# A change to a kernel

A Trainium2 kernel in Tile for eight cores. Each change is traced through the code before it is run; then its result is given, and at the end why.

## The reference

~~~python
import numpy as np
import jax
import jax.numpy as jnp
def _softmax(x, axis=-1):
    return jax.nn.softmax(x, axis=axis)
def _gelu(x):
    return jax.nn.gelu(x, approximate=True)
def _silu(x):
    return jax.nn.silu(x)
def _sigmoid(x):
    return jax.nn.sigmoid(x)
def _layernorm(x, axis=-1, eps=1e-05):
    m = jnp.mean(x, axis=axis, keepdims=True)
    v = jnp.var(x, axis=axis, keepdims=True)
    return (x - m) / jnp.sqrt(v + eps)
def _scatter_add(tgt, idx, src, axis=0):
    return tgt.at[idx].add(src)
def _segment_sum(src, seg, n):
    return jax.ops.segment_sum(src, seg, n)
kernel_name = 'mk_conv_preact_d1_conv_nhwc512_r2_c3d0ce'
def setup_float32(seed: int=0):
    np.random.seed(seed)
    _w = jnp.asarray
    def _rec_inputs():
        import jax
        import jax.numpy as jnp
        _gk = jax.random.key(0)
        x = -0.0003957 + 1 * jax.random.normal(jax.random.fold_in(_gk, 1), (8, 56, 56, 256), jnp.float32)
        return x
    x = _rec_inputs()
    def _L0_conv_setup():
        import jax, jax.numpy as jnp
        import numpy as np
        DIM = 256
        HEADS = 8
        HEAD_DIM = DIM // HEADS
        N_WIN = 7
        TOPK = 4
        SCALE = DIM ** (-0.5)
        def _grid2seq(t, rs):
            B, C, H, W = t.shape
            rh, rw = (H // rs[0], W // rs[1])
            t = t.reshape(B, HEADS, HEAD_DIM, rh, rs[0], rw, rs[1])
            t = t.transpose(0, 1, 3, 5, 4, 6, 2)
            return (t.reshape(B, HEADS, rh * rw, rs[0] * rs[1], HEAD_DIM), rh, rw)
        def _seq2grid(t, rh, rw, rs):
            B, m, nreg, _, d = t.shape
            t = t.reshape(B, m, rh, rw, rs[0], rs[1], d)
            t = t.transpose(0, 1, 6, 2, 4, 3, 5)
            return t.reshape(B, m * d, rh * rs[0], rw * rs[1])
        key = jax.random.key(0)
        ks = jax.random.split(key, 7)
        B, H, W = (8, 56, 56)
        x = jax.random.normal(ks[0], (B, H, W, DIM), dtype=jnp.float32)
        qkv_w = jax.random.normal(ks[1], (3 * DIM, DIM), dtype=jnp.float32) * DIM ** (-0.5)
        qkv_b = jnp.zeros((3 * DIM,), dtype=jnp.float32)
        lepe_w = jax.random.normal(ks[2], (DIM, 1, 3, 3), dtype=jnp.float32) * 0.1
        lepe_b = jnp.zeros((DIM,), dtype=jnp.float32)
        out_w = jax.random.normal(ks[3], (DIM, DIM), dtype=jnp.float32) * DIM ** (-0.5)
        out_b = jnp.zeros((DIM,), dtype=jnp.float32)
        return {'x': x, 'qkv_w': qkv_w, 'qkv_b': qkv_b, 'lepe_w': lepe_w, 'lepe_b': lepe_b, 'out_w': out_w, 'out_b': out_b}
    _L0_conv_all = _L0_conv_setup()
    _L0_conv_in = {k: v for k, v in _L0_conv_all.items() if k in ('qkv_w', 'qkv_b', 'lepe_w', 'lepe_b', 'out_w', 'out_b')}
    del _L0_conv_all
    return {'x': x, 'L0_conv_qkv_w': _L0_conv_in['qkv_w'], 'L0_conv_qkv_b': _L0_conv_in['qkv_b'], 'L0_conv_lepe_w': _L0_conv_in['lepe_w'], 'L0_conv_lepe_b': _L0_conv_in['lepe_b'], 'L0_conv_out_w': _L0_conv_in['out_w'], 'L0_conv_out_b': _L0_conv_in['out_b']}
def reference_float32(x, L0_conv_qkv_w, L0_conv_qkv_b, L0_conv_lepe_w, L0_conv_lepe_b, L0_conv_out_w, L0_conv_out_b):
    import jax
    import jax.numpy as jnp
    def _L0_conv_ref(x, qkv_w, qkv_b, lepe_w, lepe_b, out_w, out_b):
        import jax, jax.numpy as jnp
        import numpy as np
        DIM = 256
        HEADS = 8
        HEAD_DIM = DIM // HEADS
        N_WIN = 7
        TOPK = 4
        SCALE = DIM ** (-0.5)
        def _grid2seq(t, rs):
            B, C, H, W = t.shape
            rh, rw = (H // rs[0], W // rs[1])
            t = t.reshape(B, HEADS, HEAD_DIM, rh, rs[0], rw, rs[1])
            t = t.transpose(0, 1, 3, 5, 4, 6, 2)
            return (t.reshape(B, HEADS, rh * rw, rs[0] * rs[1], HEAD_DIM), rh, rw)
        def _seq2grid(t, rh, rw, rs):
            B, m, nreg, _, d = t.shape
            t = t.reshape(B, m, rh, rw, rs[0], rs[1], d)
            t = t.transpose(0, 1, 6, 2, 4, 3, 5)
            return t.reshape(B, m * d, rh * rs[0], rw * rs[1])
        xc = x.transpose(0, 3, 1, 2)
        N, C, H, W = xc.shape
        rs = (H // N_WIN, W // N_WIN)
        qkv = jnp.einsum('nchw,oc->nohw', xc, qkv_w) + qkv_b[None, :, None, None]
        q, k, v = jnp.split(qkv, 3, axis=1)
        def pool(t):
            t = t.reshape(N, C, N_WIN, rs[0], N_WIN, rs[1])
            return t.mean(axis=(3, 5))
        q_r = jax.lax.stop_gradient(pool(q)).transpose(0, 2, 3, 1).reshape(N, N_WIN * N_WIN, C)
        k_r = jax.lax.stop_gradient(pool(k)).reshape(N, C, N_WIN * N_WIN)
        a_r = q_r @ k_r
        _, idx_r = jax.lax.top_k(a_r, TOPK)
        idx_r = jnp.broadcast_to(idx_r[:, None], (N, HEADS, N_WIN * N_WIN, TOPK))
        qs, rh, rw = _grid2seq(q, rs)
        ks_, _, _ = _grid2seq(k, rs)
        vs, _, _ = _grid2seq(v, rs)
        bsz, nh, kv_nreg, kv_rsz, hd = ks_.shape
        q_nreg = qs.shape[2]
        idx = idx_r[:, :, :, :, None, None]
        key_g = jnp.take_along_axis(ks_[:, :, None], idx, axis=3)
        val_g = jnp.take_along_axis(vs[:, :, None], idx, axis=3)
        key_g = key_g.reshape(bsz, nh, q_nreg, TOPK * kv_rsz, hd)
        val_g = val_g.reshape(bsz, nh, q_nreg, TOPK * kv_rsz, hd)
        attn = jnp.einsum('bhnqd,bhnkd->bhnqk', qs * SCALE, key_g)
        attn = jax.nn.softmax(attn, axis=-1)
        out = jnp.einsum('bhnqk,bhnkd->bhnqd', attn, val_g)
        out = _seq2grid(out, rh, rw, rs)
        lepe = jax.lax.conv_general_dilated(v, lepe_w, window_strides=(1, 1), padding='SAME', feature_group_count=DIM, dimension_numbers=('NCHW', 'OIHW', 'NCHW'))
        lepe = lepe + lepe_b[None, :, None, None]
        out = out + lepe
        out = jnp.einsum('nchw,oc->nohw', out, out_w) + out_b[None, :, None, None]
        return out.transpose(0, 2, 3, 1)
    def _gn(v, G=32, eps=1e-05):
        B_, H_, W_, C_ = v.shape
        g = v.reshape(B_, H_, W_, G, C_ // G)
        m = jnp.mean(g, axis=(1, 2, 4), keepdims=True)
        s = jnp.var(g, axis=(1, 2, 4), keepdims=True)
        return ((g - m) / jnp.sqrt(s + eps)).reshape(v.shape)
    def _ln_c(v, eps=1e-06):
        m = jnp.mean(v, axis=-1, keepdims=True)
        s = jnp.var(v, axis=-1, keepdims=True)
        return (v - m) / jnp.sqrt(s + eps)
    def _ln_t(v, eps=1e-05):
        m = jnp.mean(v, axis=-1, keepdims=True)
        s = jnp.var(v, axis=-1, keepdims=True)
        return (v - m) / jnp.sqrt(s + eps)
    def _to_tokens(v):
        B_, H_, W_, C_ = v.shape
        return v.reshape(B_, H_ * W_, C_)
    def _from_tokens(t, like):
        return t.reshape(like.shape)
    x = x + _L0_conv_ref(_gn(x), L0_conv_qkv_w, L0_conv_qkv_b, L0_conv_lepe_w, L0_conv_lepe_b, L0_conv_out_w, L0_conv_out_b)
    return x
_drawn_inputs = setup_float32
def setup_float32(seed=0):
    import zlib
    import numpy as np
    out = dict(_drawn_inputs(seed))
    spreads = {'L0_conv_qkv_b': (0.0, 0.1), 'L0_conv_lepe_b': (0.0, 0.1), 'L0_conv_out_b': (0.0, 0.1)}
    factors = {}
    for name, (base, spread) in spreads.items():
        noise = np.random.default_rng([zlib.crc32(name.encode()), seed]).standard_normal(out[name].shape)
        drawn = base * np.exp(spread * noise) if base else spread * noise
        out[name] = jnp.asarray(drawn.astype(out[name].dtype))
    for name, factor in factors.items():
        out[name] = (out[name] * factor).astype(out[name].dtype)
    return out
def setup_inputs():
    return {k: jnp.asarray(v).astype(jnp.bfloat16) for k, v in setup_float32(0).items()}
def reference(**inputs):
    out = reference_float32(**{k: v.astype(jnp.float32) for k, v in inputs.items()})
    return jax.tree.map(lambda v: v.astype(jnp.bfloat16), out)
~~~

## The kernel

This version passes the check below.

~~~python
from contextlib import ExitStack
import numpy as np
import ml_dtypes
import concourse.bass as bass
from concourse import mybir
from concourse.libnrt import PhysicalAddress, logical_to_physical_core_id, get_dma_mask_from_physical
bf = mybir.dt.bfloat16
f32 = mybir.dt.float32
i32 = mybir.dt.int32
u32 = mybir.dt.uint32
ET = mybir.EngineType
AF = mybir.ActivationFunctionType
ALU = mybir.AluOpType
AX = mybir.AxisListType
REC = 388
def input_shard_spec():
    return {"x": (("core_a", "core_b", "hbm"), None, None, None)}
def kernel(tc, ins, outs):
    nc = tc.nc
    PE, V, A, G, SP = nc.tensor, nc.vector, nc.scalar, nc.gpsimd, nc.sync
    x = ins["x"]
    qkv_w, qkv_b = ins["L0_conv_qkv_w"], ins["L0_conv_qkv_b"]
    lepe_w, lepe_b = ins["L0_conv_lepe_w"], ins["L0_conv_lepe_b"]
    out_w, out_b = ins["L0_conv_out_w"], ins["L0_conv_out_b"]
    out = outs[0]
    outf = out[:, :, :, :].rearrange("b h w c -> b (h w) c")
    cb = np.zeros((128, 128 + 8 + 128 + 32), np.float32)
    for c in range(96):
        cb[c, 264 + c % 32] = 1.0
    cb[:, :128] = np.eye(128)
    for p in range(112):
        cb[p, 128 + (p % 14) // 2] = 1.0 / 64
    cb[:, 136:264] = 1.0
    cf = np.zeros((128, 258), np.float32)
    for p in range(128):
        cf[p, (p // 8) * 8:(p // 8) * 8 + 8] = 1.0 / 8
    cf[:, 128:256] = np.eye(128)
    for p in range(128):
        cf[p, 256 + (p // 32) % 2] = 1.0
    cb_d = nc.inline_tensor(cb.astype(ml_dtypes.bfloat16), name="cb_const")
    cf_d = nc.inline_tensor(cf, name="cf_const")
    with tc.sbuf_pool(name="sb", bufs=1) as p, tc.tile_pool(name="dr", bufs=1, space=bass.MemoryType.DRAM) as dp, ExitStack() as es:
        pro = es.enter_context(ExitStack())
        pp0 = pro.enter_context(tc.psum_pool(name="ps0", bufs=1))
        banks = [pp0.tile([128, 512], f32, name=f"B{i}")[:] for i in range(8)]
        S, O, M = [], [], []
        VD = dp.tile([2, 128, 3364], bf, name="VD")
        cbt = p.tile([128, 296], bf, name="cbt")
        cft = p.tile([128, 258], f32, name="cft")
        x_sb = [p.tile([112, 4, 256], bf, name=f"x{s}") for s in range(7)]
        w_sb = p.tile([128, 6, 256], bf, name="w_sb")
        wo_sb = p.tile([128, 2, 256], bf, name="wo_sb")
        brow = p.tile([1, 1280], bf, name="brow")
        lwx = p.tile([96, 8, 3], bf, name="lwx")
        R = [dp.tile([8, 448, 256], bf, name=f"R{s}") for s in range(7)]
        xf = x[:, :, :, :].rearrange("b h w c -> (b h w) c")
        A.dma_start(out=cbt[:], in_=cb_d[:, :])
        for s in range(7):
            SP.dma_start(out=x_sb[s][:], in_=xf[448 * s:448 * s + 448, :].rearrange("(p t) c -> p t c", t=4))
        A.dma_start(out=brow[0:1, 1024:1280], in_=out_b[:].unsqueeze(0))
        A.dma_start(out=w_sb[:], in_=qkv_w[:, :].rearrange("(k p) c -> p k c", p=128))
        A.dma_start(out=cft[:], in_=cf_d[:, :])
        A.dma_start(out=wo_sb[:], in_=out_w[:, :].rearrange("(k p) c -> p k c", p=128))
        SP.dma_start(out=brow[0:1, 0:256], in_=qkv_b[0:256].unsqueeze(0))
        for e in range(2):
            SP.dma_start(out=brow[0:1, 512 + 128 * e:640 + 128 * e].rearrange("o (k d) -> o k d", d=32),
                         in_=qkv_b[512:768].unsqueeze(0).rearrange("o (k e d) -> o e k d", k=4, e=2)[:, e])
            SP.dma_start(out=brow[0:1, 768 + 128 * e:896 + 128 * e].rearrange("o (k d) -> o k d", d=32),
                         in_=lepe_b[:].unsqueeze(0).rearrange("o (k e d) -> o e k d", k=4, e=2)[:, e])
        lwn = p.tile([32, 8, 9], bf, name="lwn")
        SP.dma_start(out=lwn[:], in_=lepe_w[:, :, :, :].rearrange("(k c) o a b -> c k (o a b)", c=32))
        I = cbt[:, 0:128]
        ones = cbt[:, 136:264]
        A.preload_act_table_set("natural_log_exp_and_others")
        with tc.collective(replica_groups=[list(range(8))], shared_outs=[r[:] for r in R], sems=7) as cc, tc.manual_schedule():
            mm = PE.matmul
            xT = [p.tile([128, 2, 448], bf, name=f"xT{s}") for s in range(7)]
            KV = p.tile([128, 49, REC], bf, name="KV")
            VTp = p.tile([128, 2, 58, 58], bf, name="VTp")
            for r in (0, 57):
                G.memset(VTp[:, :, r, :], 0.0)
                G.memset(VTp[:, :, 1:57, r], 0.0)
            XL = [p.tile([96, 2, 4, 580], bf, name=f"XL{i}") for i in range(2)]
            KVo = KV[:, :, 256:388].rearrange("p r (k e) -> p r k e", e=33)
            for k in range(4):
                G.memset(KVo[:, :, k, 32], 1.0)
            WT = p.tile([128, 2, 768], bf, name="WT")
            WTf = p.tile([128, 2, 512], f32, name="WTf")
            WoT = p.tile([128, 2, 256], bf, name="WoT")
            WTs = p.tile([128, 2, 768], bf, name="WTs")
            ob_b = p.tile([128, 256], f32, name="ob_b")
            xb = [p.tile([112, 4, 256], f32, name=f"xb{s}") for s in range(7)]
            wz = p.tile([128, 512], bf, name="wz")
            V.memset(wz[:], 0.0)
            def warm(n, b=6):
                for _ in range(n):
                    mm(banks[b][:, 0:512], wz[:, 0:128], wz[:], start=True, stop=True)
            def wt_part(h):
                bk = [banks[6], banks[7]]
                for k in range(6):
                    b = bk[0][:, k * 128:k * 128 + 128] if k < 4 else bk[1][:, (k - 4) * 128 + 256:(k - 4) * 128 + 384]
                    mm(b, w_sb[:, k, h * 128:h * 128 + 128], I, start=True, stop=True)
                V.tensor_copy(WT[:, h, 0:512], bk[0][:, 0:512])
                A.copy(WT[:, h, 512:768].rearrange("p (e k d) -> p e k d", e=2, k=4),
                       bk[1][:, 256:512].rearrange("p (k e d) -> p e k d", k=4, e=2))
                G.tensor_copy(WTf[:, h, :], WT[:, h, 0:512])
            epst = p.tile([128, 1], f32, name="epst")
            G.memset(epst[:], 1e-5)
            warm(9)
            mm(banks[7][:, 0:256], ones[0:1, :], brow[0:1, 1024:1280], start=True, stop=True)
            A.copy(ob_b[:], banks[7][:, 0:256])
            pooled = p.tile([128, 2, 49], f32, name="pooled")
            pbank = banks[7]
            for s in range(7):
                for h in range(2):
                    tb = banks[(2 * s + h) % 4]
                    tv = tb[:, 0:448].rearrange("p (r i k t) -> p t i r k", r=7, i=8, k=2, t=4)
                    for t in range(4):
                        lh = x_sb[s][:, t, h * 128:h * 128 + 128]
                        mm(tv[:, t], lh, I[0:112, 0:112], start=True, stop=True)
                        mm(pbank[:, h * 49 + s * 7:h * 49 + s * 7 + 7], lh, cbt[0:112, 128:135],
                           start=(t == 0), stop=(t == 3))
                        mm(banks[4 + h][:, 0:128], lh, lh, start=(s == 0 and t == 0), stop=(s == 6 and t == 3))
                    if h == 0:
                        A.copy(xT[s][:, h, :], tb[:, 0:448])
                    else:
                        V.tensor_copy(xT[s][:, h, :], tb[:, 0:448])
                G.tensor_tensor(xb[s][:], x_sb[s][:], ob_b[0:112, :].unsqueeze(1).to_broadcast([112, 4, 256]), ALU.add)
                if s in (3, 4):
                    wt_part(s - 3)
            wop = p.tile([128, 2, 2, 128], bf, name="wop")
            for k in range(2):
                for e in range(2):
                    G.tensor_copy(wop[:, k, e].rearrange("p (b d) -> p b d", d=32),
                                  wo_sb[:, k, :].rearrange("p (b e d) -> p e b d", b=4, e=2)[:, e])
            st = p.tile([128, 2, 2], f32, name="st")
            V.tensor_copy(pooled[:], pbank[:, 0:98].rearrange("p (h r) -> p h r", h=2))
            V.reduce_sum(st[:, 0, :], pooled[:], axis=AX.X)
            dg = p.tile([128, 128], f32, name="dgscr")
            for h in range(2):
                V.scalar_tensor_tensor(dg[:], banks[4 + h][:, 0:128], 1.0, cft[:, 128:256], ALU.mult, ALU.mult,
                                       accum_out=st[:, 1, h:h + 1])
            b0, b1 = banks[6], banks[7]
            bq_ap = [brow[0:1, 0:128], brow[0:1, 128:256]]
            bv_ap = [brow[0:1, 512 + 128 * e:640 + 128 * e] for e in range(2)]
            bl_ap = [brow[0:1, 768 + 128 * e:896 + 128 * e] for e in range(2)]
            for i in range(6):
                mm(b0[:, 300 + i:301 + i], (bq_ap + bv_ap + bl_ap)[i], ones[0:1, 0:1], start=True, stop=True)
            warm(2, 0)
            mm(b0[:, 0:4], cft[:, 0:128], st[:].rearrange("p a h -> p (a h)"), start=True, stop=True)
            warm(6, 0)
            mean = p.tile([128, 2], f32, name="mean")
            msq = p.tile([128, 2], f32, name="msq")
            var = p.tile([128, 2], f32, name="var")
            rstd = p.tile([128, 2], f32, name="rstd")
            V.tensor_scalar(mean[:], b0[:, 0:2], 1.0 / 49, None, ALU.mult)
            V.tensor_tensor(msq[:], mean[:], mean[:], ALU.mult)
            V.scalar_tensor_tensor(var[:], b0[:, 2:4], 1.0 / 3136, msq[:], ALU.mult, ALU.subtract)
            V.tensor_scalar(var[:], var[:], 0.0, None, ALU.max)
            A.activation(rstd[:], var[:], AF.Ln, bias=epst[:])
            A.activation(rstd[:], rstd[:], AF.Exp, scale=-0.5)
            y = p.tile([128, 2, 49], f32, name="y")
            for h in range(2):
                V.tensor_scalar(WTs[:, h, 256:512], WT[:, h, 256:512], rstd[:, h:h + 1], None, ALU.mult)
            for h in range(2):
                V.tensor_scalar(y[:, h, :], pooled[:, h, :], mean[:, h:h + 1], rstd[:, h:h + 1], ALU.subtract, ALU.mult)
            bcol = p.tile([128, 6], f32, name="bcol")
            V.tensor_copy(bcol[:], b0[:, 300:306])
            for lo, hi in ((512, 768), (0, 256)):
                for h in range(2):
                    V.tensor_scalar(WTs[:, h, lo:hi], WT[:, h, lo:hi], rstd[:, h:h + 1], None, ALU.mult)
            mhl = p.tile([128, 2, 2], bf, name="mhl")
            V.tensor_copy(mhl[:, :, 0], mean[:])
            V.tensor_tensor(mhl[:, :, 1], mean[:], mhl[:, :, 0], ALU.subtract)
            WTs_v = WTs[:, :, 512:768].rearrange("p h (e c) -> p h e c", e=2)
            load = {"A": 0.0, "V": 0.0}
            def on_act(cols):
                ca, cv = (61 + cols) / 1.2, (65 + cols) / 0.96
                if load["A"] + ca <= load["V"] + cv:
                    load["A"] += ca
                    return True
                load["V"] += cv
                return False
            nb = [0]
            def bank():
                b = banks[nb[0] % 6]
                nb[0] += 1
                return b
            def kproj(s):
                for f in range(2):
                    b = bank()
                    for h in range(2):
                        mm(b[:, 0:448], WTs[:, h, 256 + f * 128:384 + f * 128], xT[s][:, h, :], start=(h == 0), stop=(h == 1))
                    for e in range(2):
                        o = KV[:, s * 7:s * 7 + 7, f * 128 + e * 64:f * 128 + e * 64 + 64]
                        i = b[:, 0:448].rearrange("p (r q) -> p r q", q=64)
                        if on_act(448):
                            A.activation(o, i, AF.Copy, scale=cft[:, 256 + e:257 + e])
                        else:
                            V.tensor_scalar(o, i, cft[:, 256 + e:257 + e], None, ALU.mult)
            def vproj(r0):
                n = min(4, 49 - r0)
                b = bank()
                for r in range(r0, r0 + n):
                    s, j = divmod(r, 7)
                    for h in range(2):
                        for e in range(2):
                            mm(b[64 * e:64 * e + 64, (r - r0) * 128:(r - r0) * 128 + 128],
                               xT[s][:, h, j * 64:j * 64 + 64], WTs_v[:, h, e], start=(h == 0), stop=(h == 1))
                o = KVo[:, r0:r0 + n, :, 0:32]
                i = b[:, 0:n * 128].rearrange("p (r k d) -> p r k d", k=4, d=32)
                if on_act(n * 128):
                    A.copy(o, i)
                else:
                    V.tensor_copy(o, i)
            qr = p.tile([128, 2, 49], f32, name="qr")
            kr_ = p.tile([128, 2, 49], f32, name="kr_")
            kproj(0)
            for f in range(2):
                for half, c0 in ((0, 0), (1, 256)):
                    for h in range(2):
                        mm(b1[:, (half * 2 + f) * 49:(half * 2 + f) * 49 + 49],
                           WTf[:, h, c0 + f * 128:c0 + f * 128 + 128], y[:, h, :], start=(h == 0), stop=(h == 1))
            for f in range(2):
                V.tensor_scalar(qr[:, f, :], b1[:, f * 49:f * 49 + 49], bcol[:, f:f + 1], None, ALU.add)
            V.tensor_copy(kr_[:], b1[:, 98:196].rearrange("p (f r) -> p f r", f=2))
            load["V"] += 900
            kproj(1)
            for f in range(2):
                mm(b1[0:49, 256:305], qr[:, f, :], kr_[:, f, :], start=(f == 0), stop=(f == 1))
            ar = p.tile([49, 49], f32, name="ar")
            mx = p.tile([49, 8], f32, name="mx")
            mi = p.tile([49, 8], u32, name="mi")
            mib = p.tile([49, 4], bf, name="mib")
            iexp = p.tile([49, 49, 4], bf, name="iexp")
            ix = p.tile([1, 196], i32, name="ix")
            V.tensor_copy(ar[:], b1[0:49, 256:305])
            V.max(out=mx[:], in_=ar[:])
            V.max_index(mi[:], mx[:], ar[:])
            V.tensor_copy(mib[:], mi[:, 0:4])
            V.tensor_tensor(iexp[:], I[0:49, 0:49].unsqueeze(2).to_broadcast([49, 49, 4]),
                            mib[:].unsqueeze(1).to_broadcast([49, 49, 4]), ALU.mult)
            load["V"] += 1400
            for i in range(4):
                for h in range(2):
                    lh = WTs[:, h, i * 128:i * 128 + 128] if i < 2 else WTs_v[:, h, i - 2]
                    mm(b0[:, 320 + 2 * i:322 + 2 * i], lh, mhl[:, h, :], start=(h == 0), stop=(h == 1))
            beff = p.tile([128, 4], f32, name="beff")
            bL = p.tile([128, 2], f32, name="bL")
            bt = p.tile([128, 4], f32, name="bt")
            V.reduce_sum(bt[:], b0[:, 320:328].rearrange("p (i c) -> p i c", c=2), axis=AX.X)
            V.tensor_tensor(beff[:], bcol[:, 0:4], bt[:], ALU.subtract)
            V.tensor_tensor(bL[:], beff[:, 2:4], bcol[:, 4:6], ALU.add)
            kproj(2)
            kproj(3)
            mm(b1[0:1, 308:504], ones[0:49, 0:1], iexp[:].rearrange("p r k -> p (r k)"), start=True, stop=True)
            V.tensor_scalar(ix[:], b1[0:1, 308:504], float(REC // 2), None, ALU.mult)
            for s in range(4, 7):
                kproj(s)
            for r0 in range(0, 49, 4):
                vproj(r0)
            dgl = p.tile([96, 24, 32], bf, name="dgl")
            for dx in range(3):
                V.tensor_copy(lwx[32 * dx:32 * dx + 32], lwn[:].rearrange("p k (a b) -> p b k a", b=3)[:, dx])
            def late_consts():
                V.tensor_tensor(dgl[:], cbt[0:96, 264:296].unsqueeze(1).to_broadcast([96, 24, 32]),
                                lwx[:].rearrange("p k a -> p (k a)").unsqueeze(2).to_broadcast([96, 24, 32]), ALU.mult)
                bo = mbank()
                for e in range(2):
                    for k in range(2):
                        mm(bo[:, e * 256 + k * 128:e * 256 + k * 128 + 128], wop[:, k, e], I, start=True, stop=True)
                V.tensor_copy(WoT[:], bo[:, 0:512].rearrange("p (e o) -> p e o", e=2))
            NST, NPT = 4, 3
            stg = [p.tile([128, 4, REC], bf, name=f"stg{i}") for i in range(NST)]
            PT = [p.tile([128, 1024], bf, name=f"PT{i}") for i in range(NPT)]
            Q = [p.tile([128, 2, 448], bf, name=f"Q{i}") for i in range(2)]
            On = [p.tile([128, 4, 2, 128], bf, name=f"On{i}") for i in range(2)]
            OL = [p.tile([128, 2, 448], bf, name=f"OL{i}") for i in range(2)]
            rc = [p.tile([128, 7, 8], f32, name=f"rc{i}") for i in range(7)]
            ost = [p.tile([112, 4, 256], bf, name=f"ost{s}") for s in range(4)]
            KV32 = KV[:].rearrange("p r c -> p (r c)").bitcast(f32)
            regs = {}
            def gather(n):
                s, j = divmod(n, 7)
                if j == 0:
                    _, vals = nc.values_load_multi_w_load_instructions(
                        ix[0:1, s * 28:s * 28 + 28], engines=[ET.Pool], min_val=0, max_val=48 * (REC // 2),
                        skip_runtime_bounds_check_because="indices come from max_index over 49 columns")
                    regs[s] = vals
                for k in range(4):
                    v = regs[s][j * 4 + k]
                    G.tensor_copy(stg[n % NST][:, k, :].bitcast(f32), KV32[:, bass.ds(v, REC // 2)])
            def scores(n):
                s, j = divmod(n, 7)
                t, st_ = S[n % 2], stg[n % NST]
                for k in range(4):
                    for f in range(2):
                        for b in range(2):
                            mm(t[:, b, f * 256 + k * 64:f * 256 + k * 64 + 64],
                               st_[64 * b:64 * b + 64, k, f * 128:f * 128 + 128],
                               Q[s % 2][64 * b:64 * b + 64, f, j * 64:j * 64 + 64], start=True, stop=True,
                               tile_position=(64 * b, 0))
            def expo(n):
                A.activation(PT[n % NPT][:].rearrange("p (k b q) -> p b k q", b=2, q=64),
                             S[n % 2][:].rearrange("p b (k q) -> p b k q", q=64), AF.Exp, scale=0.0625)
            def av(n):
                s, j = divmod(n, 7)
                for f in range(2):
                    for k in range(4):
                        for e in range(2):
                            mm(O[0][:, e, f * 66:f * 66 + 66],
                               PT[n % NPT][64 * e:64 * e + 64, (f * 4 + k) * 128:(f * 4 + k) * 128 + 128],
                               stg[n % NST][64 * e:64 * e + 64, k, 256 + f * 66:322 + f * 66],
                               start=(k == 0), stop=(k == 3), tile_position=(64 * e, 0))
                q, rp = divmod(j, 2)
                Ov = O[0][:, :, 0:132].rearrange("p e (f b d) -> p e f b d", f=2, b=2)
                V.reciprocal(rc[s][:, j, :].rearrange("p (e k) -> p e k", e=2), O[0][:, :, 0:132].rearrange("p e (k d) -> p e k d", d=33)[:, :, :, 32])
                r_ = rc[s][:, j, :].rearrange("p (e f b) -> p e f b", e=2, f=2)
                for b in range(2):
                    P_ = slice(64 * b, 64 * b + 64)
                    V.tensor_tensor(On[s % 2][64 * rp:64 * rp + 64, q].rearrange("p e (f b d) -> p e f b d", f=2, b=2)[:, :, :, b],
                                    Ov[P_, :, :, b, 0:32], r_[P_, :, :, b].unsqueeze(3).to_broadcast([64, 2, 2, 32]), ALU.mult)
            mi_ = [0]
            def mbank():
                if not M:
                    return bank()
                mi_[0] += 1
                return M[mi_[0] % 2]
            def qproj(s, f, fin=None):
                b = mbank()
                for h in range(2):
                    mm(b[:, 0:448], WTs[:, h, f * 128:f * 128 + 128], xT[s][:, h, :], start=(h == 0), stop=(h == 1))
                V.tensor_scalar(Q[s % 2][:, f, :], b[:, 0:448], beff[:, f:f + 1], None, ALU.add)
            def vdump(s):
                a, b = (0 if s == 0 else 464 * s + 58), (3364 if s == 6 else 464 * s + 522)
                SP.dma_start(out=VD[:, :, a:b].rearrange("e c x -> c e x"),
                             in_=VTp[:].rearrange("p e r w -> p e (r w)")[:, :, a:b])
            def vt(s, e):
                b = mbank()
                for h in range(2):
                    mm(b[:, 0:448], WTs_v[:, h, e], xT[s][:, h, :].rearrange("p (r i j) -> p i r j", r=7, i=8),
                       start=(h == 0), stop=(h == 1))
                V.tensor_scalar(VTp[:, e, 1 + 8 * s:9 + 8 * s, 1:57], b[:, 0:448].rearrange("p (i w) -> p i w", i=8),
                                beff[:, 2 + e:3 + e], None, ALU.add)
                if e == 1:
                    vdump(s)
            Lb = {}
            def shift(s):
                for dx in range(3):
                    SP.dma_start(out=XL[s % 2][32 * dx:32 * dx + 32, :, :, 0:578].rearrange("p e g x -> p (e g) x"),
                                 in_=VD[:, :, 464 * s + dx:464 * s + dx + 578].rearrange("e (g c) x -> c (e g) x", c=32))
            def lepe(s, e):
                Lb[s, e] = mbank()
                for a in range(3):
                    for g in range(4):
                        mm(Lb[s, e][32 * g:32 * g + 32, 0:448].rearrange("p (i w) -> p i w", i=8),
                           dgl[:, (2 * g + e) * 3 + a, :],
                           XL[s % 2][:, e, g, :].rearrange("p (r w) -> p r w", w=58)[:, a:a + 8, 0:56],
                           start=(a == 0), stop=(a == 2), tile_position=(0, 32 * g))
            def ot(s, e):
                L = Lb[s, e]
                for q in range(4):
                    if q < 3:
                        o = L[:, 0:448].rearrange("p (i r j) -> p r i j", i=8, r=7)[:, 2 * q:2 * q + 2]
                        mm(o, On[s % 2][:, q, e, :], I, start=False, stop=True, skip_group_check=True)
                    else:
                        o = L[:, 0:448].rearrange("p (i r j) -> p r i j", i=8, r=7)[:, 6]
                        mm(o, On[s % 2][0:64, q, e, :], I[0:64, 0:64], start=False, stop=True, skip_group_check=True)
                V.tensor_scalar(OL[s % 2][:, e, :], L[:, 0:448], bL[:, e:e + 1], None, ALU.add)
            def proj(s, tp):
                b = mbank()
                for t in range(2):
                    for e in range(2):
                        mm(b[0:112, t * 256:t * 256 + 256], OL[s % 2][:, e, :].rearrange("p (w t) -> p t w", t=4)[:, 2 * tp + t],
                           WoT[:, e, :], start=(e == 0), stop=(e == 1))
                V.tensor_tensor(ost[s % 4][:, 2 * tp:2 * tp + 2, :], b[0:112, 0:512].rearrange("p (t c) -> p t c", t=2),
                                xb[s][:, 2 * tp:2 * tp + 2, :], ALU.add)
            def send(s):
                for arm in tc.SwitchCoreId([ET.Pool, ET.SP], n=128):
                    rank = arm.logical % 8
                    base = arm.logical - rank
                    dst = logical_to_physical_core_id(base, arm.node_id_4, trn_type="TRN2")
                    mask = get_dma_mask_from_physical(arm.pa.phys, dst)
                    pa = PhysicalAddress.from_phys(dst, node_id=arm.node_id_4)
                    if rank != 0:
                        cc.remote_dma(R[s][rank].rearrange("(p t) c -> p t c", t=4), ost[s % 4][:], remote_sem=cc.sems[s],
                                      pid=pa.pnc, routing_id=pa.rid, dma_engine_mask=mask)
                    else:
                        if s == 0:
                            cc.wait_entry_barrier(synchronizes=[r[:] for r in R])
                        n = 0
                        for r in range(1, 8):
                            ph = logical_to_physical_core_id(base + r, arm.node_id_4, trn_type="TRN2")
                            n += bin(get_dma_mask_from_physical(ph, dst)).count("1")
                        cc.wait_inc(cc.sems[s], n, acquire=[R[s][:]])
                        SP.dma_start(out=outf[1:8, 448 * s:448 * s + 448, :].rearrange("r (p t) c -> p r (t c)", p=16),
                                     in_=R[s][1:8].rearrange("r (p t) c -> p r (t c)", p=16))
            def own(s):
                SP.dma_start(out=outf[0, 448 * s:448 * s + 448, :].rearrange("(p t) c -> p t c", t=4), in_=ost[s % 4][:])
            def pieces(s):
                L = []
                add = lambda c, f, *a: L.append((c, f, a))
                if s > 0:
                    for e in range(2):
                        add(750, lepe, s - 1, e)
                        add(250, ot, s - 1, e)
                    for tp in range(2):
                        add(440, proj, s - 1, tp)
                    add(0, own, s - 1)
                    add(0, send, s - 1)
                if s < 6:
                    for f in range(2):
                        add(380, qproj, s + 1, f)
                if s + 2 < 7:
                    for e in range(2):
                        add(380, vt, s + 2, e)
                if s == 6:
                    for e in range(2):
                        add(750, lepe, 6, e)
                return L
            for f in range(2):
                qproj(0, f)
            gather(0)
            gather(1)
            gather(2)
            for s in range(2):
                for e in range(2):
                    vt(s, e)
            late_consts()
            pro.close()
            pp = es.enter_context(tc.psum_pool(name="ps", bufs=1))
            S.extend(pp.tile([128, 2, 512], f32, name=f"S{i}") for i in range(2))
            O.append(pp.tile([128, 2, 512], f32, name="O"))
            M.extend(pp.tile([128, 512], f32, name=f"M{i}") for i in range(2))
            scores(0)
            for n in range(49):
                s, j = divmod(n, 7)
                if j == 0:
                    work = pieces(s)
                    shift(s)
                    tot = sum(c for c, _, _ in work)
                    done = 0.0
                expo(n)
                if n + 1 < 49 and j < 6:
                    scores(n + 1)
                if n > 0:
                    av(n - 1)
                if n + 3 < 49:
                    gather(n + 3)
                while work and (done < tot * (j + 1) / 7 - 1 or j == 6):
                    c, f, a = work.pop(0)
                    f(*a)
                    done += c
                if n + 1 < 49 and j == 6:
                    scores(n + 1)
            av(48)
            for e in range(2):
                ot(6, e)
            for tp in range(2):
                proj(6, tp)
            own(6)
            send(6)
~~~

## The check

Each version is built for the chip and then run in the instruction-level simulator with its race detector on. The run must end, and the outputs must be finite and agree with the reference within bounds. A version can fail by a data race, a semaphore race, a deadlock, NaN or inf, wrong values, a read of memory that it has not written, or a refusal by the build. The simulator fills memory that was never written with NaN and refuses most reads of bytes that still belong to an earlier tile. Tile gives a tile its slot at its first write; tiles of one tag take their slots in the order in which the code first writes them, while other ready work may be reordered; a deadlock over slots is found when the kernel is built.

## Change 1, to the kernel above

~~~diff
--- before.py
+++ after.py
@@ -344,6 +344,8 @@
                                 beff[:, 2 + e:3 + e], None, ALU.add)
                 if e == 1:
                     vdump(s)
+                    if s > 0:
+                        shift(s - 1)
             Lb = {}
             def shift(s):
                 for dx in range(3):
@@ -393,8 +395,8 @@
                             ph = logical_to_physical_core_id(base + r, arm.node_id_4, trn_type="TRN2")
                             n += bin(get_dma_mask_from_physical(ph, dst)).count("1")
                         cc.wait_inc(cc.sems[s], n, acquire=[R[s][:]])
-                        SP.dma_start(out=outf[1:8, 448 * s:448 * s + 448, :].rearrange("r (p t) c -> p r (t c)", p=16),
-                                     in_=R[s][1:8].rearrange("r (p t) c -> p r (t c)", p=16))
+                        for r in range(1, 8):
+                            SP.dma_start(out=outf[r, 448 * s:448 * s + 448, :], in_=R[s][r])
             def own(s):
                 SP.dma_start(out=outf[0, 448 * s:448 * s + 448, :].rearrange("(p t) c -> p t c", t=4), in_=ost[s % 4][:])
             def pieces(s):
@@ -414,6 +416,8 @@
                 if s + 2 < 7:
                     for e in range(2):
                         add(380, vt, s + 2, e)
+                if s == 5:
+                    add(0, shift, 6)
                 if s == 6:
                     for e in range(2):
                         add(750, lepe, 6, e)
@@ -437,7 +441,6 @@
                 s, j = divmod(n, 7)
                 if j == 0:
                     work = pieces(s)
-                    shift(s)
                     tot = sum(c for c, _, _ in work)
                     done = 0.0
                 expo(n)
~~~

### Trace

1. Hunks in order.
 - `vdump(s)` in `vt(s, 1)` is followed by `shift(s - 1)` when s > 0. It touches `VD` and `XL[(s-1)%2]` on the SP queue.
 - In `send`, rank 0's single DMA of `R[s][1:8]` becomes seven, `outf[r, 448*s:448*s+448, :]` from `R[s][r]`. It touches DRAM, the SP queue and the DMA completion semaphores.
 - `pieces(5)` gains `add(0, shift, 6)` at its end.
 - The main loop loses `shift(s)` at j == 0.
 No PSUM bank, pool tag or tile is added.

2. Name check. `vt` now calls `shift`, whose `def` stands below it. The first call to `vt` comes after `late_consts`, `send`, `own` and `pieces` are all defined, so the closure is bound.

3. Does each strip still get exactly one shift? In the prologue, vt(0,1) has s = 0 and gives none; vt(1,1) gives shift(0). `pieces(s)` for s = 0..4 runs vt(s+2,1) and so gives shift(1)..shift(5). `pieces(5)` has no vt, since 5+2 is not below 7, and the added line gives shift(6). The zero-cost last item is drained because the `while` condition contains `j == 6`. That makes seven shifts, 0 to 6, each once.

4. Are the `VD` bytes written first? shift(s) reads from 464s to 464s+2+578 = 464s+580, which is padded rows 8s to 8s+9. vdump(s) writes rows 8s+1 to 8s+8, with row 0 added at s = 0 and row 57 at s = 6.
 - shift(0) reads rows 0 to 9: vdump(0) gives 0..8 and vdump(1) gives 9..16, both already issued.
 - shift(3), issued after vdump(4), reads rows 24..33: vdump(2) gives 17..24, vdump(3) 25..32, vdump(4) 33..40.
 - shift(6) reads rows 48..57, ending at 2784+580 = 3364. vdump(5) gives 41..48 and vdump(6) gives 49..57, issued in period 4.
 The Trainium skill's DMA page warns that a DMA reading what an earlier one wrote needs the completion semaphore, even on one queue. `VD` is a pool tile, so the overlap is a tracked RAW dependency and Tile emits that wait. The shorter distance costs time only.

5. Is `XL` overwritten while an older strip is still wanted? shift(s+1) writes slot (s+1)%2, last used by strip s-1. Within `pieces(s)` the order is lepe(s-1,0), lepe(s-1,1), later vt(s+2,1) with shift(s+1).
 - Period 0: shift(1) writes the unused XL[1].
 - Period 1: both lepe(0) calls read XL[0], then shift(2) writes it.
 - Period 4: lepe(3) reads XL[1], then shift(5) writes it.
 - Period 5: lepe(4) reads XL[0], then shift(6) writes it. Period 6 reads XL[1] for lepe(5), then XL[0] for lepe(6).
 Every reader is emitted before the overwrite, so the WAR edge from PE to SP points the right way. `lepe` reaches column 9*58+55 = 577, inside the written 0:578.

6. Can SP now block on something that needs SP later? In period s the SP sequence is own(s-1), send(s-1), vdump(s+2), shift(s+1). The old sequence put shift(s+1) at the head of the next period, directly after vdump(s+2). The SP order is therefore identical, including shift(6) after send(4) and before own(5). shift(s+1) waits on lepe(s-1), whose own input, shift(s-1), was issued a full period or more earlier. No cycle closes. Rank 0's `wait_inc` depends on the other ranks' sends, which do not wait for rank 0's output.

7. Do the seven DMAs move the same bytes? The old view `r (p t) c -> p r (t c)` with p = 16 permutes source and destination alike, a plain copy of 448×256 per r. `outf[r, ...]` and `R[s][r]` are both [448, 256] bf16, r = 1..7. Row 0 belongs to `own`. The destinations are disjoint, so no order between the seven is needed. 448 divides by 16 and descriptor counts are far below 65,535.

8. Is each new read after the arrival? `cc.wait_inc(cc.sems[s], n, acquire=[R[s][:]])` stands before the loop and acquires the whole of `R[s]`. The inner `r` reuses the name of the counting loop, which has finished and left `n` complete. The remote increments are unchanged.

9. Are seven completions in one `SwitchCoreId` arm balanced against the other arms? The arms already differed, with one SP DMA only for rank 0. Tile has 8 DMA-HW processors, and seven DMAs need not outnumber them. How the arms are joined is not printed; no printed line restricts an arm to one DMA.

10. Weighing. No fault was found. The riskiest new access is the early write of XL[s%2], closed by `add(750, lepe, s - 1, e)` preceding `add(380, vt, s + 2, e)`. The remaining doubt is the bookkeeping of seven DMAs in an arm. The forecast is a pass.

Verdict before the run: it passes the check (chance of passing: 86 in 100).

### Result

The version passed the check.

## Why change 1 passed

A near version gave wrong values:

~~~text
AssertionError: relative error 1.499683e-01 > 2e-2
assert 0.1499682759234663 < 0.02
~~~

From that version to this one:

~~~diff
--- before.py
+++ after.py
@@ -347,6 +347,4 @@
                     if s > 0:
                         shift(s - 1)
-                    if s == 6:
-                        shift(6)
             Lb = {}
             def shift(s):
@@ -419,4 +417,6 @@
                     for e in range(2):
                         add(380, vt, s + 2, e)
+                if s == 5:
+                    add(0, shift, 6)
                 if s == 6:
                     for e in range(2):
~~~

It holds because each `XL` slot is refilled only after the strip in it has been read, in code order. `XL` has two buffers, so `shift(6)` and `shift(4)` share `XL[0]`, and `lepe(4, e)` runs from `pieces(5)`. Here `add(0, shift, 6)` is the last item of `pieces(5)`, behind both `add(750, lepe, s - 1, e)` entries. The refills with strips 2 to 5 are safe because `vt(s + 2, 1)`, which calls `shift(s + 1)`, also stands behind `lepe(s - 1, e)`; strips 0 and 1 go into slots that hold no earlier strip.

The near version called `shift(6)` inside `vt(6, 1)`, in period 4, straight after `shift(5)`. That put strip 6 in `XL[0]` one period before `lepe(4, e)`. Dependencies follow the order in which the code writes the accesses (a rule of Tile), so `lepe(4, e)` was ordered after the overwrite. No race arises; it read finite bytes of the wrong strip. The message, `relative error 1.499683e-01 > 2e-2`, names no strip, but the differing lines only move `shift(6)`, so strip 4's positional term is the cause. `lepe(6, e)` still found its data.

The `VD` rows for `shift(6)` were complete after `vdump(6)` in either version, so the reader's turn on the slot decides, not the source. The seven output DMAs read `R[s]` after `acquire=[R[s][:]]`.

On a chip. No chip run of this version is shown, and a pass in the simulator leaves that open.

The trace in hindsight. The forecast was right. Step 5 decided it: its period 5 line, "lepe(4) reads XL[0], then shift(6) writes it", is exactly the order that the near version broke. Step 3's count of seven shifts, step 4's rows (24..33 for strip 3, 48..57 for strip 6) and step 5's last column 577 recount correctly. Step 10 names `vt` as the closing line, which covers strips 2 to 5; for strip 6 the closing line is `add(0, shift, 6)`, as step 5 shows. Step 9 rested on left-out lines about the join of the arms; the pass settles that seven DMAs in rank 0's arm build and run in the simulator.

To carry over. When a prefetch into a two-slot buffer is moved earlier, check for every strip, the last one above all, that the reader of the strip two before it is emitted ahead of the refill; the source data being ready is not enough.
